# Gated cross-attention followed by a gated feed-forward layer with sign weights

A Trainium2 kernel in raw Bass, and a series of changes to it. Each change is traced through the code, then its result is given.

The kernel adds tanh-gated cross-attention to each of 16 tokens blocks of `X`, then adds a layer-normed feed-forward whose weights are reduced to their signs. Keys and queries are split into 16-bit parts, transposed by the tensor engine, and a software pipeline in `steps` runs every engine through the attention of one block per step, with part of the next blocks' work mixed in. A second phase handles groups of four blocks through `up` and `down` matmuls. All eight PSUM banks are reused for several purposes. Order between engines comes from explicit counting semaphores, and so does much of the order between dependent instructions of one engine; the rest is program order, as for accumulating matmuls.

## The inputs

The reference program's inputs, by name, type and shape:

~~~text
x: float32 [16, 128, 256]
ctx_512: float32 [16, 128, 64]
g_xattn: float32 [1]
g_ffn: float32 [1]
L0_ffn_up_weight: float32 [1024, 256]
L0_ffn_down_weight: float32 [256, 1024]
L0_ffn_up_scale: float32 [1024]
L0_ffn_down_scale: float32 [256]
L0_ffn_output_scale: float32 [1]
~~~

## The kernel

This version passes the check below.

~~~python
import concourse.bass as bass
from concourse import mybir
from contextlib import ExitStack
def flamingo_kernel(nc: bass.Bass, x, ctx_in, g_xattn, g_ffn, up_w, down_w, up_s, down_s, out_s, out):
    fp32, bf16, fp16 = mybir.dt.float32, mybir.dt.bfloat16, mybir.dt.float16
    ALU, ACT, AX = mybir.AluOpType, mybir.ActivationFunctionType, mybir.AxisListType
    B, S, E = x.shape
    KF = ctx_in.shape[2]
    D = 8
    KVH = KF // D
    QH = E // D
    G = QH // KVH
    JP = KVH // 2
    HID = up_w.shape[0]
    HK = HID // 128
    FC = E // 128
    GB = 4
    NG = B // GB
    EPS = 1e-5
    SCALE = float(D) ** -0.5
    SHIFT = float(2 ** 20)
    UP_TARGET = 64.0
    ONE = 3 * D
    NC = KVH
    PIPE = 2
    es = ExitStack()
    with es:
        def sb(name, shape, dt):
            return es.enter_context(nc.sbuf_tensor(name, shape, dt))
        def pb(name, shape, dt):
            return es.enter_context(nc.psum_tensor(name, shape, dt))
        def sem(name):
            return es.enter_context(nc.semaphore(name))
        X = sb("X", [128, B, E], fp32)
        CTX = sb("CTX", [128, B, KF], fp32)
        KP = sb("KP", [128, B * KVH, 2, 32], bf16)
        KR = sb("KR", [128, B * KVH, D], fp32)
        KTA = sb("KTA", [128, B, JP * 128], bf16)
        KTS = [sb(f"KTS{i}", [128, JP, 128], bf16) for i in range(2)]
        KTT = [sb(f"KTT{i}", [128, JP, 128], bf16) for i in range(2)]
        VA = sb("VA", [128, B, KVH * 32], fp32)
        V = [sb(f"V{i}", [128, KVH, 32], fp32) for i in range(2)]
        Q = sb("Q", [128, QH, D], fp32)
        QS = sb("QS", [128, QH, 2, 32], fp16)
        QT = [sb(f"QT{i}", [128, JP, G * 128], fp16) for i in range(2)]
        NM = [sb(f"NM{i}", [128, 2, 2, 2, G], fp32) for i in range(2)]
        MP = sb("MP", [128, 2, 2, 2, G], fp16)
        MT = [sb(f"MT{i}", [32, 128], fp16) for i in range(2)]
        P = [sb(f"P{i}", [128, KVH, G * 128], fp32) for i in range(2)]
        OS = sb("OS", [128, G * 128], fp32)
        RC = [sb(f"RC{i}", [128, G, 4], fp32) for i in range(2)]
        AO = [sb(f"AO{i}", [128, 2, 4, G, D], fp32) for i in range(2)]
        ST1 = sb("ST1", [128, B, 6], fp32)
        MV1 = sb("MV1", [128, B, 2], fp32)
        VE1 = sb("VE1", [128, B], fp32)
        RS1 = sb("RS1", [128, B], fp32)
        MR1 = sb("MR1", [128, B], fp32)
        NB1 = sb("NB1", [128, B], fp32)
        HALF = sb("HALF", [128, B], fp32)
        IDF = sb("IDF", [128, 128], fp32)
        IDH = sb("IDH", [128, 128], fp16)
        IDB = sb("IDB", [128, 128], bf16)
        GX = sb("GX", [128, 1], fp32)
        TX = sb("TX", [128, 1], fp32)
        GF = sb("GF", [128, 1], fp32)
        TF = sb("TF", [128, 1], fp32)
        OSC = sb("OSC", [128, 1], fp32)
        DS = sb("DS", [128, E], fp32)
        CS = sb("CS", [128, E], fp32)
        US = sb("US", [128, HK], fp32)
        UN = sb("UN", [128, HK], fp32)
        um = sb("um", [128, 1], fp32)
        uma = sb("uma", [128, 1], fp32)
        umg = sb("umg", [128, 1], fp32)
        umr = sb("umr", [128, 1], fp32)
        fac = sb("fac", [128, 1], fp32)
        UW = sb("UW", [128, HK, E], fp32)
        DW = sb("DW", [128, FC, HID], fp32)
        NEG = sb("NEG", [128, HK * E], fp16)
        SU = sb("SU", [128, HK, E], fp16)
        SD = sb("SD", [128, FC, HID], fp16)
        UT = sb("UT", [128, FC, HID], fp16)
        DT = sb("DT", [128, HK, E], fp16)
        ST2 = sb("ST2", [128, GB, 6], fp32)
        MV2 = sb("MV2", [128, GB, 2], fp32)
        VE2 = sb("VE2", [128, GB], fp32)
        RS2 = sb("RS2", [128, GB], fp32)
        XN = sb("XN", [128, GB, E], fp32)
        XH = sb("XH", [128, 2, GB, E], fp16)
        XT = sb("XT", [128, 2, FC, GB * 128], fp16)
        HF = [sb(f"HF{i}", [128, 512], fp32) for i in range(2)]
        HP = [sb(f"HP{i}", [128, 2, 512], fp16) for i in range(4)]
        YS = sb("YS", [128, GB, E], fp32)
        PS_ = [pb(f"PS{i}", [128, 512], fp32) for i in range(2)]
        PT_ = [pb(f"PT{i}", [128, 512], fp32) for i in range(2)]
        PQ = pb("PQ", [128, 512], fp32)
        PM = pb("PM", [128, 512], fp32)
        PO = pb("PO", [128, 512], fp32)
        PX = pb("PX", [128, 512], fp32)
        PQh, PQb, PMh = PQ[:, :].bitcast(fp16), PQ[:, :].bitcast(bf16), PM[:, :].bitcast(fp16)
        KBANK = [b[:, :].bitcast(bf16) for b in (PQ, PM, PO, PX)]
        SBANK = [b[:, :].bitcast(fp16) for b in (PS_[0], PS_[1], PQ, PS_[0])]
        UPB = [PS_[0], PS_[1], PM]
        YB = [PT_[0], PT_[1], PO, PX]
        ld_ctx = sem("ld_ctx")
        ld_x = [sem(f"ld_x{i}") for i in range(NG)]
        ld_small = sem("ld_small")
        ld_g = sem("ld_g")
        ld_w = [sem(f"ld_w{i}") for i in range(2)]
        ident = sem("ident")
        zeroed = sem("zeroed")
        k_hi, k_r1, k_mid, k_r2, k_lo = (sem(n) for n in ("k_hi", "k_r1", "k_mid", "k_r2", "k_lo"))
        v_ready = sem("v_ready")
        k_tr, k_ev = sem("k_tr"), [sem(f"k_ev{i}") for i in range(2)]
        st_ready, mv_ready, ve_ready, rs_ready, mr_ready, nb_ready = (
            sem(n) for n in ("st_ready", "mv_ready", "ve_ready", "rs_ready", "mr_ready", "nb_ready"))
        tx_ready = sem("tx_ready")
        q_ready, hi_ready, lo_ready = sem("q_ready"), sem("hi_ready"), sem("lo_ready")
        qtr_done, qt_ready = sem("qtr_done"), [sem(f"qt_ready{i}") for i in range(2)]
        kts_ld = [sem(f"kts_ld{i}") for i in range(2)]
        ktt_ld = [sem(f"ktt_ld{i}") for i in range(2)]
        v_ld = [sem(f"v_ld{i}") for i in range(2)]
        s_done, max_done = sem("s_done"), sem("max_done")
        mh_ready, mp_ready, mtr_done, mt_ready = sem("mh_ready"), sem("mp_ready"), sem("mtr_done"), sem("mt_ready")
        m_ld = [sem(f"m_ld{i}") for i in range(2)]
        t_done, exp_done = sem("t_done"), sem("exp_done")
        pv_done, os_ready, otr_done = sem("pv_done"), sem("os_ready"), sem("otr_done")
        rc_ready, ao_ready, x1_ready = sem("rc_ready"), sem("ao_ready"), sem("x1_ready")
        neg_done, sign_done = sem("neg_done"), sem("sign_done")
        wtr_done, wt_ready = sem("wtr_done"), sem("wt_ready")
        um_ready, uma_ready, us_step, un_ready, cs_ready = (
            sem(n) for n in ("um_ready", "uma_ready", "us_step", "un_ready", "cs_ready"))
        st2_ready, mv2_ready, ve2_ready, rs2_ready, xn_ready, xh_ready, xl_ready = (
            sem(n) for n in ("st2_ready", "mv2_ready", "ve2_ready", "rs2_ready", "xn_ready", "xh_ready", "xl_ready"))
        xtr_done, xt_ready = sem("xtr_done"), sem("xt_ready")
        up_done, h_ready, hh_ready, hl_ready, down_done, y_done = (
            sem(n) for n in ("up_done", "h_ready", "hh_ready", "hl_ready", "down_done", "y_done"))
        ys_ready, y_ready, stored = sem("ys_ready"), sem("y_ready"), sem("stored")
        block = es.enter_context(nc.Block())
        HEAD, TAIL = (-2, -1, 0, 1), (B - 2, B - 1, B)
        LOOP = (2, B - 2)
        def steps(engine, step):
            for t in HEAD:
                step(t, t % 2, t)
            with engine.Fori(0, (LOOP[1] - LOOP[0]) // PIPE) as i:
                for u in range(PIPE):
                    step(i * PIPE + LOOP[0] + u, (LOOP[0] + u) % 2, None)
            for t in TAIL:
                step(t, t % 2, t)
        def has(t, d):
            return t is None or 0 <= t + d < B
        def turn(t, par, d):
            odd = (par + d) % 2
            return (t + d - odd) // 2 + 1 if isinstance(t, int) else (t + (d - odd)) // 2 + 1
        @block.sync
        def _(sp):
            sp.dma_start(CTX[:, :, :], ctx_in.rearrange("b s f -> s b f")).then_inc(ld_ctx, 16)
            for n in range(NG):
                sp.dma_start(X[:, n * GB:(n + 1) * GB, :],
                             x[n * GB:(n + 1) * GB, :, :].rearrange("b s f -> s b f")).then_inc(ld_x[n], 16)
            sp.dma_start(UW[:, :, :], up_w.rearrange("(k p) f -> p k f", p=128)).then_inc(ld_w[0], 16)
            sp.dma_start(DW[:, :, :], down_w.rearrange("(c p) h -> p c h", p=128)).then_inc(ld_w[1], 16)
            def shift_rows(b, hf, par):
                sp.dma_start(QT[par][ONE:128:32, 2 * hf:2 * hf + 2, :], MT[hf][:, :]).then_inc(m_ld[hf], 16)
            def step(t, par, tt):
                nxt = 1 - par
                if has(tt, 2):
                    if tt is None or tt >= 0:
                        sp.wait_ge(s_done, NC * (t + 1))
                    if tt == -2:
                        sp.wait_ge(k_ev[0], B // 4)
                        sp.wait_ge(k_ev[1], B // 4)
                    sp.dma_start(KTS[par][:, :, :], KTA[:, bass.ds(t + 2, 1), :].rearrange(
                        "p o (j t) -> p (o j) t", j=JP)).then_inc(kts_ld[par], 16)
                if has(tt, 1):
                    if tt is None or tt >= 1:
                        sp.wait_ge(t_done, NC * t)
                    sp.dma_start(KTT[nxt][:, :, :], KTA[:, bass.ds(t + 1, 1), :].rearrange(
                        "p o (j t) -> p (o j) t", j=JP)).then_inc(ktt_ld[nxt], 16)
                if has(tt, 0):
                    sp.wait_ge(mt_ready, 2 * t + 2)
                    shift_rows(t, 1, par)
                if has(tt, 1):
                    if tt == -1:
                        sp.wait_ge(v_ready, 3)
                    if tt is None or tt >= 1:
                        sp.wait_ge(pv_done, 2 * t)
                    sp.dma_start(V[nxt][:, :, :], VA[:, bass.ds(t + 1, 1), :].rearrange(
                        "p o (j c) -> p (o j) c", j=KVH)).then_inc(v_ld[nxt], 16)
                    sp.wait_ge(mt_ready, 2 * (t + 1) + 1)
                    shift_rows(t + 1, 0, nxt)
            steps(sp, step)
            for n in range(NG):
                for i in range(GB):
                    sp.wait_ge(y_ready, n * GB + i + 1)
                    sp.dma_start(out[n * GB + i, :, :], X[:, n * GB + i, :]).then_inc(stored, 16)
            sp.wait_ge(stored, 16 * B)
        @block.gpsimd
        def _(pool):
            nc.gpsimd.memset(IDF[:, :], 0.0).then_inc(zeroed, 1)
            pool.wait_ge(zeroed, 1)
            nc.gpsimd.affine_select(out=IDF[:, :], in_=IDF[:, :], compare_op=ALU.not_equal, fill=1.0, base=0,
                                    pattern=[[-1, 128]], channel_multiplier=1).then_inc(ident, 1)
            nc.gpsimd.memset(HALF[:, :], -0.5).then_inc(x1_ready, 1)
            va = VA[:, :, :].rearrange("p b (j c) -> p (b j) c", c=32)
            nc.gpsimd.memset(va[:, :, D:D + 1], 1.0).then_inc(v_ready, 1)
            nc.gpsimd.memset(va[:, :, D + 1:32], 0.0).then_inc(v_ready, 1)
            def inverse_roots(n):
                r = slice(n * GB, (n + 1) * GB)
                pool.wait_ge(x1_ready, 1)
                pool.wait_ge(ve_ready, n + 1)
                nc.gpsimd.tensor_tensor(RS1[:, r], VE1[:, r], HALF[:, r], ALU.pow).then_inc(rs_ready, 1)
            weights = ((UW[:, :, :].rearrange("p a b -> p (a b)"), SU[:, :, :].rearrange("p a b -> p (a b)")),
                       (DW[:, :, :].rearrange("p a b -> p (a b)"), SD[:, :, :].rearrange("p a b -> p (a b)")))
            def negative(n):
                pool.wait_ge(ld_w[n], 16)
                if n:
                    pool.wait_ge(sign_done, n)
                nc.gpsimd.tensor_scalar(NEG[:, :], weights[n][0], 0.0, None, ALU.is_lt).then_inc(neg_done, 1)
            def positive(n):
                pool.wait_ge(neg_done, 2 * n + 1)
                nc.gpsimd.tensor_scalar(weights[n][0], weights[n][0], 0.0, None, ALU.is_gt).then_inc(neg_done, 1)
            def sign(n):
                pool.wait_ge(neg_done, 2 * n + 2)
                nc.gpsimd.tensor_tensor(weights[n][1], weights[n][0], NEG[:, :], ALU.subtract).then_inc(sign_done, 1)
            def step(t, par, tt):
                if tt == -2:
                    inverse_roots(0)
                if has(tt, 2):
                    pool.wait_ge(hi_ready, t + 3)
                    nc.gpsimd.tensor_tensor(
                        QS[:, :, 1, 0:ONE].rearrange("p h (r d) -> p h r d", d=D),
                        Q[:, :, :].rearrange("p h (o d) -> p h o d", o=1).to_broadcast([128, QH, 3, D]),
                        QS[:, :, 0, 0:ONE].rearrange("p h (r d) -> p h r d", d=D),
                        ALU.subtract).then_inc(lo_ready, 1)
                if tt in (-2, -1, 0):
                    inverse_roots(tt + 3)
                if has(tt, -1):
                    pool.wait_ge(ao_ready, 2 * t)
                    xb = X[:, bass.ds(t - 1, 1), :].rearrange("p o f -> p (o f)")
                    nc.gpsimd.tensor_tensor(xb, xb, AO[1 - par][:, :, :, :, :].rearrange("p h c g d -> p (h c g d)"),
                                            ALU.add).then_inc(x1_ready, 1)
                if tt == -2:
                    pool.wait_ge(um_ready, 1)
                    nc.gpsimd.partition_all_reduce(uma[:, :], um[:, :], 128,
                                                   bass.bass_isa.ReduceOp.max).then_inc(uma_ready, 1)
                if tt == -1:
                    negative(0)
                if tt == 0:
                    positive(0)
                if tt == 1:
                    sign(0)
                if tt == B - 2:
                    negative(1)
                    positive(1)
                    sign(1)
                if tt == B - 1:
                    pool.wait_ge(ve2_ready, 1)
                    nc.gpsimd.tensor_tensor(RS2[:, :], VE2[:, :], HALF[:, 0:GB], ALU.pow).then_inc(rs2_ready, 1)
            steps(pool, step)
            with pool.Fori(0, NG - 1) as n:
                pool.wait_ge(ve2_ready, n + 2)
                nc.gpsimd.tensor_tensor(RS2[:, :], VE2[:, :], HALF[:, 0:GB], ALU.pow).then_inc(rs2_ready, 1)
        @block.scalar
        def _(act):
            act.dma_start(GX[:, :], g_xattn[None, :].to_broadcast([128, 1])).then_inc(ld_g, 16)
            act.dma_start(GF[:, :], g_ffn[None, :].to_broadcast([128, 1])).then_inc(ld_g, 16)
            act.dma_start(OSC[:, :], out_s[None, :].to_broadcast([128, 1])).then_inc(ld_small, 16)
            act.dma_start(DS[:, :], down_s[None, :].to_broadcast([128, E])).then_inc(ld_small, 16)
            act.dma_start(US[:, :], up_s.rearrange("(k p) -> p k", p=128),
                          allow_slow_non_contiguous=True).then_inc(ld_small, 16)
            act.wait_ge(k_r1, 1)
            nc.scalar.copy(KP[:, :, 0, D:2 * D], KR[:, :, :]).then_inc(k_mid, 1)
            act.wait_ge(ld_g, 32)
            nc.scalar.activation(TX[:, :], GX[:, :], ACT.Tanh).then_inc(tx_ready, 1)
            nc.scalar.activation(TF[:, :], GF[:, :], ACT.Tanh).then_inc(tx_ready, 1)
            act.wait_ge(tx_ready, 1)
            nc.scalar.mul(VA[:, :, :].rearrange("p b (j c) -> p (b j) c", c=32)[:, :, 0:D],
                          CTX[:, :, :].rearrange("p b (j d) -> p (b j) d", d=D), TX[:, 0:1]).then_inc(v_ready, 1)
            for i in range(1, B // 2, 2):
                act.wait_ge(k_tr, i + 1)
                nc.scalar.copy(KTA[:, 2 * i:2 * i + 2, :].rearrange("p b n -> p (b n)"),
                               KBANK[i % 4][:, 0:1024]).then_inc(k_ev[1], 1)
            def step(t, par, tt):
                for c in range(NC):
                    if has(tt, 0):
                        act.wait_ge(t_done, NC * t + c + 1)
                        if tt is None or tt >= 2:
                            if c % 4 == 0:
                                act.wait_ge(pv_done, 2 * (t - 2) + c // 4 + 1)
                        nc.scalar.activation(P[par][:, c, :], PT_[c % 2][:, :], ACT.Exp,
                                             scale=SCALE).then_inc(exp_done, 1)
                    if c == 0 and has(tt, 2):
                        if tt in HEAD:
                            act.wait_ge(nb_ready, 1)
                        if tt is None or tt >= -1:
                            act.wait_ge(lo_ready, t + 2)
                        for side in range(2):
                            nc.scalar.activation(
                                Q[:, :, :].rearrange("p (j g s) d -> p j g s d", j=JP, s=2)[:, :, :, side, :],
                                X[:, bass.ds(t + 2, 1), :].rearrange(
                                    "p o (j s g d) -> p (o j) s g d", j=JP, s=2, d=D)[:, :, side, :, :],
                                ACT.Identity, bias=NB1[:, bass.ds(t + 2, 1)],
                                scale=RS1[:, bass.ds(t + 2, 1)]).then_inc(q_ready, 1)
                    if c == 1 and has(tt, 2):
                        act.wait_ge(q_ready, 2 * (t + 3))
                        if tt != -2:
                            act.wait_ge(qtr_done, 2 * (t + 2))
                        nc.scalar.copy(QS[:, :, 0, 0:ONE].rearrange("p h (r d) -> p h r d", d=D),
                                       Q[:, :, :].rearrange("p h (o d) -> p h o d", o=1).to_broadcast(
                                           [128, QH, 3, D])).then_inc(hi_ready, 1)
                    if c == 2 and has(tt, -1):
                        act.wait_ge(pv_done, 2 * t)
                        act.wait_ge(otr_done, 2 * t - 1)
                        nc.scalar.copy(OS[:, :], PO[:, :]).then_inc(os_ready, 1)
                    if c == 5 and has(tt, 0):
                        act.wait_ge(pv_done, 2 * t + 1)
                        if tt is None or tt >= 1:
                            act.wait_ge(otr_done, 2 * t)
                        nc.scalar.copy(OS[:, :], PO[:, :]).then_inc(os_ready, 1)
                    if c == 6 and has(tt, 2):
                        act.wait_ge(qtr_done, 2 * (t + 2) + 1)
                        if tt is None or tt >= 0:
                            act.wait_ge(t_done, NC * t + 4)
                        nc.scalar.copy(QT[par][:, 0:2, :].rearrange("p a n -> p (a n)"),
                                       PQh[:, 0:1024]).then_inc(qt_ready[0], 1)
                if tt == HEAD[-1]:
                    act.wait_ge(nb_ready, NG)
                if tt == B - 1:
                    act.wait_ge(xn_ready, 1)
                    nc.scalar.copy(XH[:, 0, :, :], XN[:, :, :]).then_inc(xh_ready, 1)
            steps(act, step)
            def hidden(n, k, first, more):
                act.wait_ge(up_done, n * HK + k + 1)
                if k >= 2 or not first:
                    act.wait_ge(hl_ready, n * HK + k - 1)
                nc.scalar.activation(HF[k % 2][:, :], UPB[k % 3][:, :], ACT.Relu,
                                     scale=UN[:, k:k + 1]).then_inc(h_ready, 1)
                if k >= 4:
                    act.wait_ge(down_done, n * (HK - 1) + k - 3)
                elif k == 3 and not first:
                    act.wait_ge(y_done, n * GB)
                elif not first:
                    act.wait_ge(down_done, n * (HK - 1) + k - 2)
                nc.scalar.activation(HP[k % 4][:, 0, :], UPB[k % 3][:, :], ACT.Relu,
                                     scale=UN[:, k:k + 1]).then_inc(hh_ready, 1)
                if k == 4 and more:
                    act.wait_ge(xn_ready, n + 2)
                    act.wait_ge(xtr_done, 2 * n + 2)
                    nc.scalar.copy(XH[:, 0, :, :], XN[:, :, :]).then_inc(xh_ready, 1)
            act.wait_ge(un_ready, 1)
            for k in range(HK):
                hidden(0, k, True, True)
            with act.Fori(1, NG - 1) as n:
                for k in range(HK):
                    hidden(n, k, False, True)
            for k in range(HK):
                hidden(NG - 1, k, False, False)
        @block.vector
        def _(dve):
            CX = CTX[:, :, :].rearrange("p b (j d) -> p (b j) d", d=D)
            nc.vector.memset(KP[:, :, 0, ONE + 1:32], 0.0)
            nc.vector.memset(KP[:, :, 0, ONE:ONE + 1], SHIFT)
            nc.vector.memset(QS[:, :, :, ONE:32], 0.0)
            dve.wait_ge(ident, 1)
            nc.vector.tensor_copy(IDH[:, :], IDF[:, :])
            nc.vector.tensor_copy(IDB[:, :], IDF[:, :]).then_inc(ident, 1)
            dve.wait_ge(ld_ctx, 16)
            nc.vector.tensor_copy(KP[:, :, 0, 0:D], CX).then_inc(k_hi, 1)
            dve.wait_ge(k_hi, 1)
            nc.vector.tensor_tensor(KR[:, :, :], CX, KP[:, :, 0, 0:D], ALU.subtract).then_inc(k_r1, 1)
            dve.wait_ge(k_mid, 1)
            nc.vector.tensor_tensor(KP[:, :, 0, 2 * D:3 * D], KR[:, :, :], KP[:, :, 0, D:2 * D],
                                    ALU.subtract).then_inc(k_lo, 1)
            dve.wait_ge(k_lo, 1)
            nc.vector.tensor_copy(KP[:, :, 1, :], KP[:, :, 0, :]).then_inc(k_lo, 1)
            def statistics(n):
                r = slice(n * GB, (n + 1) * GB)
                dve.wait_ge(ld_x[n], 16)
                for b in range(n * GB, (n + 1) * GB):
                    nc.vector.bn_stats(ST1[:, b, :], X[:, b, :]).then_inc(st_ready, 1)
                for b in range(n * GB, (n + 1) * GB):
                    dve.wait_ge(st_ready, b + 1)
                    nc.vector.bn_aggr(MV1[:, b, :], ST1[:, b, :]).then_inc(mv_ready, 1)
                dve.wait_ge(mv_ready, (n + 1) * GB)
                nc.vector.tensor_scalar(VE1[:, r], MV1[:, r, 1], EPS, None, ALU.add).then_inc(ve_ready, 1)
            def offsets(n):
                r = slice(n * GB, (n + 1) * GB)
                dve.wait_ge(rs_ready, n + 1)
                nc.vector.scalar_tensor_tensor(NB1[:, r], MV1[:, r, 0], -1.0, RS1[:, r], ALU.mult,
                                               ALU.mult).then_inc(nb_ready, 1)
            statistics(0)
            for i in range(0, B // 2, 2):
                dve.wait_ge(k_tr, i + 1)
                nc.vector.tensor_copy(KTA[:, 2 * i:2 * i + 2, :].rearrange("p b n -> p (b n)"),
                                      KBANK[i % 4][:, 0:1024]).then_inc(k_ev[0], 1)
                if i == 0:
                    offsets(0)
            def largest_scale():
                dve.wait_ge(ld_small, 48)
                nc.vector.tensor_reduce(um[:, :], US[:, :], AX.X, ALU.max,
                                        apply_absolute_value=True).then_inc(um_ready, 1)
            def output_factors():
                dve.wait_ge(uma_ready, 1)
                nc.vector.tensor_scalar(umg[:, :], uma[:, :], 1e-30, None, ALU.max).then_inc(us_step, 1)
                dve.wait_ge(us_step, 1)
                nc.vector.reciprocal(umr[:, :], umg[:, :]).then_inc(us_step, 1)
                dve.wait_ge(us_step, 2)
                nc.vector.tensor_scalar(UN[:, :], US[:, :], umr[:, 0:1], UP_TARGET, ALU.mult,
                                        ALU.mult).then_inc(un_ready, 1)
                dve.wait_ge(tx_ready, 2)
                nc.vector.tensor_scalar(fac[:, :], umg[:, :], TF[:, 0:1], 1.0 / UP_TARGET, ALU.mult,
                                        ALU.mult).then_inc(us_step, 1)
                dve.wait_ge(us_step, 3)
                nc.vector.tensor_scalar(CS[:, :], DS[:, :], OSC[:, 0:1], fac[:, 0:1], ALU.mult,
                                        ALU.mult).then_inc(cs_ready, 1)
            def signs_out(i):
                dve.wait_ge(wtr_done, i + 1)
                dst = UT[:, i, :] if i < FC else DT[:, 4 * (i - FC):4 * (i - FC) + 4, :].rearrange("p k n -> p (k n)")
                nc.vector.tensor_copy(dst, SBANK[i][:, 0:1024]).then_inc(wt_ready, 1)
            def tokens_at(n, i):
                return X[:, bass.ds(n * GB + i, 1), :].rearrange("p o f -> p (o f)")
            def norm_group(n):
                dve.wait_ge(x1_ready, n * GB + GB + 1)
                for i in range(GB):
                    nc.vector.bn_stats(ST2[:, i, :], tokens_at(n, i)).then_inc(st2_ready, 1)
            def aggregate_group(n):
                for i in range(GB):
                    nc.vector.bn_aggr(MV2[:, i, :], ST2[:, i, :]).then_inc(mv2_ready, 1)
                dve.wait_ge(mv2_ready, n * GB + GB)
                nc.vector.tensor_scalar(VE2[:, :], MV2[:, :, 1], EPS, None, ALU.add).then_inc(ve2_ready, 1)
            def apply_group(n):
                dve.wait_ge(rs2_ready, n + 1)
                for i in range(GB):
                    last = nc.vector.tensor_scalar(XN[:, i, :], tokens_at(n, i), MV2[:, i, 0:1], RS2[:, i:i + 1],
                                                   ALU.subtract, ALU.mult)
                last.then_inc(xn_ready, 1)
            def low_group(n):
                dve.wait_ge(xh_ready, n + 1)
                nc.vector.tensor_tensor(XH[:, 1, :, :], XN[:, :, :], XH[:, 0, :, :], ALU.subtract).then_inc(xl_ready, 1)
            def tokens_out(n, p, first):
                dve.wait_ge(xtr_done, 2 * n + p + 1)
                if p == 0 and not first:
                    dve.wait_ge(up_done, HK * n)
                nc.vector.tensor_copy(XT[:, p, :, :].rearrange("p c n -> p (c n)"), PQh[:, 0:1024]).then_inc(xt_ready, 1)
            def maxima(t, c, par):
                dve.wait_ge(s_done, NC * t + c + 1)
                nc.vector.tensor_reduce(NM[par][:, c // 4, c % 2, c // 2 % 2, :], PS_[c % 2][:, :].rearrange(
                    "p (g t) -> p g t", g=G), AX.X, ALU.max, negate=True).then_inc(max_done, 1)
            def shift_high(b, hf, par, first):
                dve.wait_ge(max_done, NC * b + 4 * hf + 4)
                if not first:
                    dve.wait_ge(mtr_done, 2 * b + hf)
                nc.vector.tensor_scalar(MP[:, :, 0, :, :].rearrange("p s a g -> p s (a g)"),
                                        NM[par][:, hf, :, :, :].rearrange("p s a g -> p s (a g)"), 1.0 / SHIFT, None,
                                        ALU.mult).then_inc(mh_ready, 1)
            def shift_low(b, hf, par):
                dve.wait_ge(mh_ready, 2 * b + hf + 1)
                nc.vector.scalar_tensor_tensor(MP[:, :, 1, :, :].rearrange("p s a g -> p s (a g)"),
                                               NM[par][:, hf, :, :, :].rearrange("p s a g -> p s (a g)"), 1.0 / SHIFT,
                                               MP[:, :, 0, :, :].rearrange("p s a g -> p s (a g)"), ALU.mult,
                                               ALU.subtract).then_inc(mp_ready, 1)
            def shift_out(b, hf, first):
                dve.wait_ge(mtr_done, 2 * b + hf + 1)
                if not first:
                    dve.wait_ge(m_ld[hf], 16 * b)
                nc.vector.tensor_copy(MT[hf][:, :], PMh[0:32, 0:128]).then_inc(mt_ready, 1)
            def stacked_out(b, r, par, old):
                dve.wait_ge(qtr_done, 2 * b + r + 1)
                if old:
                    dve.wait_ge(t_done, NC * (b - 2) + 4 * r + 4)
                nc.vector.tensor_copy(QT[par][:, 2 * r:2 * r + 2, :].rearrange("p a n -> p (a n)"),
                                      PQh[:, 0:1024]).then_inc(qt_ready[r], 1)
            by_head = PX[:, :].rearrange("p (g c r) -> p g c r", g=G, c=4)
            def reciprocals(b, hf):
                dve.wait_ge(otr_done, 2 * b + hf + 1)
                nc.vector.reciprocal(RC[hf][:, :, :], by_head[:, :, :, D]).then_inc(rc_ready, 1)
            def normalise(b, hf, par, old):
                dve.wait_ge(rc_ready, 2 * b + hf + 1)
                if old:
                    dve.wait_ge(x1_ready, b)
                nc.vector.tensor_tensor(
                    AO[par][:, hf, :, :, :].rearrange("p c g d -> p g c d"), by_head[:, :, :, 0:D],
                    RC[hf][:, :, :].rearrange("p g (c o) -> p g c o", o=1).to_broadcast([128, G, 4, D]),
                    ALU.mult).then_inc(ao_ready, 1)
            def step(t, par, tt):
                nxt = 1 - par
                for c in range(NC):
                    if c == 2 and has(tt, 1):
                        stacked_out(t + 1, 1, nxt, tt is None or tt >= 1)
                    if c == 6 and has(tt, 1):
                        shift_out(t + 1, 0, tt == -1)
                    if has(tt, 1):
                        maxima(t + 1, c, nxt)
                    if c == 0:
                        if has(tt, 0):
                            shift_low(t, 1, par)
                        if has(tt, -1):
                            reciprocals(t - 1, 0)
                    if c == 1:
                        if has(tt, -1):
                            normalise(t - 1, 0, nxt, tt is None or tt >= 3)
                        if has(tt, 0):
                            shift_out(t, 1, tt == 0)
                    if c == 3 and has(tt, 1):
                        shift_high(t + 1, 0, nxt, tt == -1)
                    if c == 4:
                        if has(tt, 1):
                            shift_low(t + 1, 0, nxt)
                        if has(tt, -1):
                            reciprocals(t - 1, 1)
                    if c == 5 and has(tt, -1):
                        normalise(t - 1, 1, nxt, False)
                    if c == 7 and has(tt, 1):
                        shift_high(t + 1, 1, nxt, False)
                    if tt == B - 1:
                        if c == 2:
                            signs_out(0)
                            signs_out(1)
                        if c == 3:
                            norm_group(0)
                            dve.wait_ge(st2_ready, GB)
                            aggregate_group(0)
                        if c == 5:
                            signs_out(2)
                        if c == 6:
                            apply_group(0)
                            low_group(0)
                        if c == 7:
                            signs_out(3)
                            tokens_out(0, 0, True)
                            tokens_out(0, 1, True)
                if tt in (-1, 0, 1):
                    offsets(tt + 2)
                if tt in (-2, -1, 0):
                    statistics(tt + 3)
                if tt == -2:
                    largest_scale()
                if tt == 1:
                    output_factors()
            steps(dve, step)
            def group(n, first, more):
                for k in range(HK):
                    if more and k == 1:
                        dve.wait_ge(st2_ready, (n + 1) * GB + GB)
                    dve.wait_ge(hh_ready, n * HK + k + 1)
                    nc.vector.tensor_tensor(HP[k % 4][:, 1, :], HF[k % 2][:, :], HP[k % 4][:, 0, :],
                                            ALU.subtract).then_inc(hl_ready, 1)
                    if more:
                        if k == 0:
                            norm_group(n + 1)
                        if k == 1:
                            aggregate_group(n + 1)
                        if k == 3:
                            apply_group(n + 1)
                        if k == 5:
                            low_group(n + 1)
                        if k >= 6:
                            tokens_out(n + 1, k - 6, False)
                if first:
                    dve.wait_ge(cs_ready, 1)
                for i in range(GB + 1):
                    if i < GB:
                        dve.wait_ge(y_done, n * GB + i + 1)
                        nc.vector.tensor_tensor(YS[:, i, :], YB[i][:, 0:E], CS[:, :], ALU.mult).then_inc(ys_ready, 1)
                    if i:
                        dve.wait_ge(ys_ready, n * GB + i)
                        xi = tokens_at(n, i - 1)
                        nc.vector.tensor_tensor(xi, xi, YS[:, i - 1, :], ALU.add).then_inc(y_ready, 1)
            group(0, True, True)
            with dve.Fori(1, NG - 1) as n:
                group(n, False, True)
            group(NG - 1, False, False)
        @block.tensor
        def _(pe):
            pe.wait_ge(ident, 2)
            pe.wait_ge(k_lo, 2)
            for i in range(B // 2):
                if i >= 4:
                    pe.wait_ge(k_ev[i % 2], (i - 4) // 2 + 1)
                for a in range(2 * JP):
                    g0 = (2 * i * KVH) + 2 * a
                    last = nc.tensor.transpose(KBANK[i % 4][:, a * 128:(a + 1) * 128],
                                               KP[:, g0:g0 + 2, :, :].rearrange("p j o c -> p (j o c)"), IDB[:, :])
                last.then_inc(k_tr, 1)
            def stack(b, r):
                pe.wait_ge(lo_ready, b + 1)
                for a in range(2):
                    for g in range(G):
                        h0 = 2 * ((2 * r + a) * G + g)
                        last = nc.tensor.transpose(
                            PQh[:, (a * G + g) * 128:(a * G + g + 1) * 128],
                            QS[:, h0:h0 + 2, :, :].rearrange("p h c r -> p (h c r)"), IDH[:, :])
                last.then_inc(qtr_done, 1)
            def scores(b, c, par):
                rows = slice(64 * (c % 2), 64 * (c % 2) + 64)
                for g in range(G):
                    last = nc.tensor.matmul(PS_[c % 2][:, g * 128:(g + 1) * 128],
                                            QT[par][rows, c // 2, g * 128:(g + 1) * 128],
                                            KTS[par][rows, c // 2, :], start=True, stop=True)
                last.then_inc(s_done, 1)
            def shifted(b, c, par):
                rows = slice(64 * (c % 2), 64 * (c % 2) + 64)
                nc.tensor.matmul(PT_[c % 2][:, :], KTT[par][rows, c // 2, :], QT[par][rows, c // 2, :],
                                 start=True, stop=True).then_inc(t_done, 1)
            def sums(b, hf, par):
                for c in range(4):
                    last = nc.tensor.matmul(PO[32 * c:32 * c + 32, :], V[par][:, 4 * hf + c, :],
                                            P[par][:, 4 * hf + c, :], start=True, stop=True)
                last.then_inc(pv_done, 1)
            def queries_back(b, hf):
                pe.wait_ge(os_ready, 2 * b + hf + 1)
                for g in range(G):
                    last = nc.tensor.transpose(PX[:, g * 128:(g + 1) * 128], OS[:, g * 128:(g + 1) * 128], IDF[:, :])
                last.then_inc(otr_done, 1)
            def shift_back(b, hf):
                pe.wait_ge(mp_ready, 2 * b + hf + 1)
                nc.tensor.transpose(PMh[0:32, 0:128], MP[:, :, :, :, :].rearrange("p a b c g -> p (a b c g)"),
                                    IDH[:, :]).then_inc(mtr_done, 1)
            def signs(i):
                pe.wait_ge(sign_done, 1 if i < FC else 2)
                if i == 3:
                    pe.wait_ge(wt_ready, 1)
                for a in range(8):
                    if i < FC:
                        src = SU[:, a, i * 128:(i + 1) * 128]
                    else:
                        k, c = 4 * (i - FC) + a // FC, a % FC
                        src = SD[:, c, k * 128:(k + 1) * 128]
                    last = nc.tensor.transpose(SBANK[i][:, a * 128:(a + 1) * 128], src, IDH[:, :])
                last.then_inc(wtr_done, 1)
            def tokens(n, p, first):
                if p == 0:
                    pe.wait_ge(xh_ready, n + 1)
                    if first:
                        pe.wait_ge(wt_ready, 3)
                    else:
                        pe.wait_ge(xt_ready, 2 * n)
                else:
                    pe.wait_ge(xl_ready, n + 1)
                    pe.wait_ge(xt_ready, 2 * n + 1)
                for c in range(FC):
                    for i in range(GB):
                        a = c * GB + i
                        last = nc.tensor.transpose(PQh[:, a * 128:(a + 1) * 128],
                                                   XH[:, p, i, c * 128:(c + 1) * 128], IDH[:, :])
                last.then_inc(xtr_done, 1)
            def step(t, par, tt):
                nxt = 1 - par
                for c in range(NC):
                    if has(tt, 1):
                        if c == 0:
                            pe.wait_ge(kts_ld[nxt], 16 * turn(t, par, 1))
                            pe.wait_ge(qt_ready[0], t + 2)
                        if c == 4:
                            pe.wait_ge(qt_ready[1], t + 2)
                        if tt != -1 or c >= 2:
                            pe.wait_ge(max_done, NC * (t + 1) + c - 1)
                        scores(t + 1, c, nxt)
                    if has(tt, 0):
                        if c == 0:
                            pe.wait_ge(ktt_ld[par], 16 * turn(t, par, 0))
                            pe.wait_ge(m_ld[0], 16 * (t + 1))
                        if c == 4:
                            pe.wait_ge(m_ld[1], 16 * (t + 1))
                        if tt != 0 or c >= 2:
                            pe.wait_ge(exp_done, NC * t + c - 1)
                        shifted(t, c, par)
                    if c == 0 and has(tt, 1):
                        pe.wait_ge(qt_ready[0], t + 2)
                        stack(t + 1, 1)
                    if c == 1:
                        if has(tt, 0):
                            pe.wait_ge(mt_ready, 2 * t + 1)
                            shift_back(t, 1)
                        if has(tt, -1):
                            pe.wait_ge(exp_done, NC * t)
                            pe.wait_ge(os_ready, 2 * t - 1)
                            sums(t - 1, 1, nxt)
                    if c == 3 and has(tt, -1):
                        pe.wait_ge(ao_ready, 2 * t - 1)
                        queries_back(t - 1, 1)
                    if c == 4 and has(tt, 0):
                        pe.wait_ge(v_ld[par], 16 * turn(t, par, 0))
                        pe.wait_ge(exp_done, NC * t + 4)
                        if tt != 0:
                            pe.wait_ge(os_ready, 2 * t)
                        sums(t, 0, par)
                    if c == 5:
                        if tt == -2:
                            pe.wait_ge(k_ev[0], B // 4 - 1)
                        if tt == -1:
                            for i in range(2):
                                pe.wait_ge(k_ev[i], B // 4)
                        if has(tt, 1):
                            if tt != -1:
                                pe.wait_ge(mt_ready, 2 * (t + 1))
                            shift_back(t + 1, 0)
                        if has(tt, 2):
                            if tt != -2:
                                pe.wait_ge(qt_ready[1], t + 2)
                            stack(t + 2, 0)
                    if c == 7 and has(tt, 0):
                        if tt != 0:
                            pe.wait_ge(ao_ready, 2 * t)
                        queries_back(t, 0)
                    if tt == B - 1:
                        if c == 2:
                            pe.wait_ge(max_done, NC * B)
                            signs(0)
                            signs(1)
                        if c == 3:
                            signs(2)
                        if c == 5:
                            signs(3)
                        if c == 7:
                            tokens(0, 0, True)
                            tokens(0, 1, True)
            steps(pe, step)
            def up(n, k, first):
                if k == 0:
                    pe.wait_ge(xt_ready, 2 * n + 2)
                    if first:
                        pe.wait_ge(mt_ready, 2 * B)
                        pe.wait_ge(wt_ready, 4)
                if k >= 3:
                    pe.wait_ge(hh_ready, n * HK + k - 2)
                elif not first:
                    pe.wait_ge(hh_ready, n * HK + (-1, 0, -2)[k])
                for p in range(2):
                    for c in range(FC):
                        last = nc.tensor.matmul(UPB[k % 3][:, :], UT[:, c, k * 128:(k + 1) * 128], XT[:, p, c, :],
                                                start=(p == 0 and c == 0), stop=(p == 1 and c == FC - 1))
                last.then_inc(up_done, 1)
            def down(n, k, first):
                pe.wait_ge(hl_ready, n * HK + k + 1)
                for i in range(GB):
                    if k == 0:
                        if not first:
                            pe.wait_ge(ys_ready, n * GB + i - GB + 1)
                        elif i == 0:
                            pe.wait_ge(exp_done, NC * B)
                            pe.wait_ge(os_ready, 2 * B)
                            pe.wait_ge(ao_ready, 2 * B)
                    for p in range(2):
                        last = nc.tensor.matmul(YB[i][:, 0:E], HP[k % 4][:, p, i * 128:(i + 1) * 128], DT[:, k, :],
                                                start=(k == 0 and p == 0), stop=(k == HK - 1 and p == 1))
                    if k == HK - 1:
                        last.then_inc(y_done, 1)
                if k < HK - 1:
                    last.then_inc(down_done, 1)
            def group(n, first, more):
                for k in range(HK + 2):
                    if k < HK:
                        up(n, k, first)
                    if k >= 2:
                        if more and k >= HK:
                            tokens(n + 1, k - HK, False)
                        down(n, k - 2, first)
            group(0, True, True)
            with pe.Fori(1, NG - 1) as n:
                group(n, False, True)
            group(NG - 1, False, False)
_INS = ['x', 'ctx_512', 'g_xattn', 'g_ffn', 'L0_ffn_up_weight', 'L0_ffn_down_weight', 'L0_ffn_up_scale',
        'L0_ffn_down_scale', 'L0_ffn_output_scale']
def kernel(**inputs):
    import numpy as _np
    import concourse.bacc as _bacc
    from concourse import mybir as _mybir
    from concourse.bass_utils import run_bass_kernel_spmd as _run
    nc = _bacc.Bacc("TRN2", target_bir_lowering=False, num_devices=1)
    arrays, args = {}, []
    for name in _INS:
        a = _np.ascontiguousarray(inputs[name])
        arrays[f"in_{name}"] = a
        args.append(nc.dram_tensor(f"in_{name}", a.shape, _mybir.dt.from_np(a.dtype), kind="ExternalInput").ap())
    args.append(nc.dram_tensor("out_0", inputs['x'].shape, _mybir.dt.float32, kind="ExternalOutput").ap())
    flamingo_kernel(nc, *args)
    r = _run(nc, [arrays], core_ids=[0])
    return r.results[0]["out_0"]
~~~

## The check

Each version is built for the chip and then run in the instruction-level simulator with its race detector on. The run must end, and the outputs must be finite and agree with the reference within bounds. A version can fail by a data race (a PSUM bank conflict among them), a semaphore race, a deadlock, NaN or inf, wrong values, a read of memory that it has not written, or a refusal by the build. The simulator fills memory that was never written with NaN and refuses most reads of bytes that still belong to an earlier tile.

## Change 1, to the kernel above

~~~diff
--- before.py
+++ after.py
@@ -207,7 +207,6 @@
             nc.gpsimd.memset(va[:, :, D + 1:32], 0.0).then_inc(v_ready, 1)
             def inverse_roots(n):
                 r = slice(n * GB, (n + 1) * GB)
-                pool.wait_ge(x1_ready, 1)
                 pool.wait_ge(ve_ready, n + 1)
                 nc.gpsimd.tensor_tensor(RS1[:, r], VE1[:, r], HALF[:, r], ALU.pow).then_inc(rs_ready, 1)
             weights = ((UW[:, :, :].rearrange("p a b -> p (a b)"), SU[:, :, :].rearrange("p a b -> p (a b)")),
~~~

The change removes the `x1_ready` wait from `inverse_roots`, leaving `ve_ready` as its only wait before the `pow` that writes `RS1`. Two things are to be checked: whether the memset of `HALF` is complete, and ordered by some remaining wait, before that `pow` reads it, and whether the `x1_ready` counts awaited in `norm_group` and `normalise` still match its increments.

`nc.gpsimd.memset(HALF[:, :], -0.5)` raises only `x1_ready`. `inverse_roots(0)` opens gpsimd step -2 and now waits only for `ve_ready` 1, which the vector engine raises at the end of `statistics(0)`. The one gpsimd count awaited on the vector engine before that is `ident`, raised by `affine_select`, which stands ahead of the `HALF` memset. The `zeroed` wait covers only the memset of `IDF`. The Trainium skill ("GPSIMD Engine Reference") states that completion gates what waits on an instruction's semaphore and does not hold back the next Pool instruction. The `pow` therefore reads `HALF` with nothing ordering it after the memset, a data race. The stale reads that page measures are of another core's partitions; here each core reads its own sixteen, so it is the check's rule that is broken.

`x1_ready` still receives 1 from the memset and 16 from the additions into `xb`. `norm_group(n)` awaits 4n + 5, the memset plus blocks through 4n + 3. `normalise` awaits `b`, which covers block b - 2, the earlier user of `AO[par]`. These counts hold.

Verdict: it fails with a data race.

Result: the version failed with a data race.

~~~text
RaceCondition: Single-core race (core 0)
READ(HALF) without proper synchronization with prior op WRITE(HALF) which is Pool instruction #8, but this READ is only synchronized with Pool instructions through #7.
Prior Instruction I-223 :  PL Memset out=[dt.float32@HALF_set:[[16, 128], [1, 16]]] mode=Const constant=3204448256  update:S[x1_ready]++1
Current Instruction I-227 :  PL TensorTensor wait:S[ve_ready]>=1 out=[dt.float32@RS1_set:[[16, 128], [1, 4]]] in=[dt.float32@VE1_set:[[16, 128], [1, 4]], dt.float32@HALF_set:[[16, 128], [1, 4]]] op=AluOpType.pow  update:S[rs_ready]++1
~~~

## Change 2, to the kernel above

~~~diff
--- before.py
+++ after.py
@@ -541,8 +541,6 @@
             steps(dve, step)
             def group(n, first, more):
                 for k in range(HK):
-                    if more and k == 1:
-                        dve.wait_ge(st2_ready, (n + 1) * GB + GB)
                     dve.wait_ge(hh_ready, n * HK + k + 1)
                     nc.vector.tensor_tensor(HP[k % 4][:, 1, :], HF[k % 2][:, :], HP[k % 4][:, 0, :],
                                             ALU.subtract).then_inc(hl_ready, 1)
~~~

The change removes the vector engine's `st2_ready` wait at `k == 1` of `group`, which preceded `aggregate_group(n + 1)`. Two things are to be checked: whether the `ST2` rows that `norm_group(n + 1)` writes are complete before `bn_aggr` reads them, and whether the `mv2_ready` wait still covers every `MV2` row that the `VE2` instruction reads.

At `k == 0` of `group(0, True, True)`, `norm_group(1)` issues four `bn_stats` into the rows of `ST2`. At `k == 1` the vector engine waits for `hh_ready` 2, issues one subtraction, then `bn_aggr` on row 0. `hh_ready` 2 comes from `hidden(0, 1, True, True)`, which waits for `up_done` 2; `up(0, 0, True)` awaits `xt_ready` 2, raised in vector step `B - 1`, before `norm_group(1)`. No wait left on this path depends on any of the four `bn_stats`, so row 0 is read while its write is not known to be complete.

The Trainium skill ("VectorE: DVE Perf Modes") states that the DRAIN does not make a same-engine read-after-write safe. In the cases measured there, one intervening Vector operation removed the stale value; here four stand between each row's write and read, so what is broken is the check's ordering rule.

`dve.wait_ge(mv2_ready, n * GB + GB)` is untouched. Each group adds four counts, and for group 1 it awaits 8, so `VE2` reads four finished `MV2` rows. The race on `ST2` remains.

Verdict: it fails with a data race.

Result: the version failed with a data race.

~~~text
RaceCondition: Single-core race (core 0)
READ(ST2) without proper synchronization with prior op WRITE(ST2) which is DVE instruction #385, but this READ is only synchronized with DVE instructions through #382.
Prior Instruction I-1327 : DVE BNStats wait:S[x1_ready]>=9 out=[dt.float32@ST2_set:[[24, 128], [1, 6]]] in=[dt.float32@X_set+1024:[[4096, 128], [1, 256]]]  update:S[st2_ready]++1
Current Instruction I-1333 : DVE BNStatsAggregate out=[dt.float32@MV2_set:[[8, 128], [1, 2]]] in=[dt.float32@ST2_set:[[24, 128], [1, 6]]]  update:S[mv2_ready]++1
~~~

## Change 3, to the kernel above

~~~diff
--- before.py
+++ after.py
@@ -244,19 +244,8 @@
                     pool.wait_ge(um_ready, 1)
                     nc.gpsimd.partition_all_reduce(uma[:, :], um[:, :], 128,
                                                    bass.bass_isa.ReduceOp.max).then_inc(uma_ready, 1)
-                if tt == -1:
-                    negative(0)
-                if tt == 0:
-                    positive(0)
-                if tt == 1:
-                    sign(0)
-                if tt == B - 2:
-                    negative(1)
-                    positive(1)
-                    sign(1)
-                if tt == B - 1:
-                    pool.wait_ge(ve2_ready, 1)
-                    nc.gpsimd.tensor_tensor(RS2[:, :], VE2[:, :], HALF[:, 0:GB], ALU.pow).then_inc(rs2_ready, 1)
+                if tt in (0, 1):
+                    negative(tt)
             steps(pool, step)
             with pool.Fori(0, NG - 1) as n:
                 pool.wait_ge(ve2_ready, n + 2)
@@ -281,7 +270,21 @@
                 act.wait_ge(k_tr, i + 1)
                 nc.scalar.copy(KTA[:, 2 * i:2 * i + 2, :].rearrange("p b n -> p (b n)"),
                                KBANK[i % 4][:, 0:1024]).then_inc(k_ev[1], 1)
+            def layer_norm(b):
+                for side in range(2):
+                    nc.scalar.activation(
+                        Q[:, :, :].rearrange("p (j g s) d -> p j g s d", j=JP, s=2)[:, :, :, side, :],
+                        X[:, bass.ds(b, 1), :].rearrange(
+                            "p o (j s g d) -> p (o j) s g d", j=JP, s=2, d=D)[:, :, side, :, :],
+                        ACT.Identity, bias=NB1[:, bass.ds(b, 1)],
+                        scale=RS1[:, bass.ds(b, 1)]).then_inc(q_ready, 1)
             def step(t, par, tt):
+                if has(tt, 2):
+                    if tt in HEAD:
+                        act.wait_ge(nb_ready, 1)
+                    if tt is None or tt >= -1:
+                        act.wait_ge(lo_ready, t + 2)
+                    layer_norm(t + 2)
                 for c in range(NC):
                     if has(tt, 0):
                         act.wait_ge(t_done, NC * t + c + 1)
~~~

The change replaces the gpsimd step's weight-sign calls and first `RS2` computation with `negative(0)` and `negative(1)` at steps 0 and 1, and adds a `layer_norm` call opening each scalar step where `has(tt, 2)` holds, keeping the activations at `c == 0`. Two things are to be checked: whether `q_ready` counts match the completed writes of `Q`, and whether `sign_done` reaches every count awaited.

In scalar step -2, `layer_norm(0)` issues two activations into `Q`, side 0 then side 1. The block kept at `c == 0` then waits for `nb_ready` 1, already reached, skips the `lo_ready` wait because `tt` is -2, and writes side 0 of `Q` again. No wait between them concerns `q_ready`, so the second write of the same bytes is unordered against the first: a data race. These two writes carry equal values, but the count goes wrong as well. Each step where `has(tt, 2)` holds now adds 4 to `q_ready` while the wait asks for `2 * (t + 3)`. At step -1 it asks for 4, which step -2 alone supplies, so the copy into `QS` is not held for block 1's writes.

`sign_done` is raised only inside `sign`, which no line calls now. At gpsimd step 1, `negative(1)` waits for `sign_done` 1 and stops its queue for good; `signs` on the tensor engine awaits 1 and 2 as well. That is a deadlock, yet it lies at step 1. The doubled write of `Q` in step -2 is met first.

Verdict: it fails with a data race.

Result: the version failed with a data race.

~~~text
RaceCondition: Single-core race (core 0)
WRITE(Q) without proper synchronization with prior op WRITE(Q) which is Activation instruction #14, but this WRITE is only synchronized with Activation instructions through #11.
Prior Instruction I-338 : ACT Activation wait:S[nb_ready]>=1 out=[dt.float32@Q_set:[[256, 128], [16, 16], [1, 8]]] in=[dt.float32@X_set:[[4096, 128], [64, 4], [1, 32]], dt.float32@NB1_set:[[16, 128], [1, 1]], dt.float32@RS1_set:[[16, 128], [1, 1]], 0] func=ActivationFunctionType.Identity  update:S[q_ready]++1
Current Instruction I-341 : ACT Activation wait:S[nb_ready]>=1 out=[dt.float32@Q_set:[[256, 128], [16, 16], [1, 8]]] in=[dt.float32@X_set:[[4096, 128], [64, 4], [1, 32]], dt.float32@NB1_set:[[16, 128], [1, 1]], dt.float32@RS1_set:[[16, 128], [1, 1]], 0] func=ActivationFunctionType.Identity  update:S[q_ready]++1
~~~

## Change 4, to the kernel above

~~~diff
--- before.py
+++ after.py
@@ -182,7 +182,7 @@
                     shift_rows(t, 1, par)
                 if has(tt, 1):
                     if tt == -1:
-                        sp.wait_ge(v_ready, 3)
+                        sp.wait_ge(v_ready, 1)
                     if tt is None or tt >= 1:
                         sp.wait_ge(pv_done, 2 * t)
                     sp.dma_start(V[nxt][:, :, :], VA[:, bass.ds(t + 1, 1), :].rearrange(
~~~

The change lowers the sync engine's `v_ready` wait at step -1, ahead of the first copy from `VA` to `V`, from 3 to 1. Two things are to be checked: whether the scalar engine's product in columns `0:D` of `VA` is ordered before that copy, and whether both gpsimd memsets of columns `D:32` are ordered before it.

`v_ready` gets one count from each of the two gpsimd memsets and one from the scalar product `nc.scalar.mul(VA...`, so a wait for 1 does not by itself cover all three. Before step -1, however, the sync engine passes step -2, where it waits for `k_ev[0]` and `k_ev[1]` to reach `B // 4`, which is 4. Four counts of `k_ev[1]` mean the scalar copy of i = 7 is complete. The product precedes that copy on the scalar queue, and the Trainium skill ("TensorE: Matmul & The Clock Gate") states that ACT and DVE are strict FIFO and GPSIMD is strict FIFO per Q7. Columns `0:D` are finished.

Four counts of `k_ev[0]` mean the vector copy of i = 6 is complete. Between i = 0 and i = 2 the vector engine runs `offsets(0)`, which waits for `rs_ready` 1. That count is raised by the `pow` of `inverse_roots(0)`, which gpsimd issues after both memsets and which completes only when all eight cores have finished it. Each core took the memsets first, so columns `D:32` are finished too. Later copies from `VA` follow these same waits in the sync program.

Verdict: it passes the check.

Result: the version passed the check.
